# A change to a kernel

A Trainium2 kernel in raw Bass. Each change is traced through the code before it is run; then its result is given, and at the end why.

## The inputs

From the reference program:

~~~python
kernel_name = 'mk_gnn_ffn_d1_gnn_r64_a4e554'
~~~

The reference program's inputs, by name, type and shape:

~~~text
x: float32 [10000, 768]
src: int32 [5000]
dst: int32 [5000]
L0_gnn_W1: float32 [768, 768]
L0_gnn_a_src1: float32 [8, 96]
L0_gnn_a_dst1: float32 [8, 96]
L0_gnn_b1: float32 [768]
L0_gnn_W2: float32 [768, 768]
L0_gnn_a_src2: float32 [1, 768]
L0_gnn_a_dst2: float32 [1, 768]
L0_gnn_b2: float32 [768]
L0_ffn_gate_w: float32 [768, 8]
L0_ffn_w1: float32 [8, 768, 48]
L0_ffn_b1: float32 [8, 1, 48]
L0_ffn_w2: float32 [8, 48, 768]
L0_ffn_b2: float32 [8, 1, 768]
~~~

## The kernel

This version passes the check below. Parts that the changes do not touch are left out, as marked.

~~~python
from contextlib import ExitStack
import concourse.bass as bass
from concourse import mybir
ALU = mybir.AluOpType
ACT = mybir.ActivationFunctionType
AX = mybir.AxisListType
F32 = mybir.dt.float32
F32R = mybir.dt.float32r
BF16 = mybir.dt.bfloat16
I32 = mybir.dt.int32
P = 128
N, D = 10000, 768
E = 5000
KC = D // P
HEADS, HC = 8, 96
HR = P // HEADS
GE = 512
TG = GE // P
ET = -(-E // P)
EP = ET * P
EG = EP // GE
NG = -(-N // GE)
EXPERTS, HID = 8, 48
FH = EXPERTS * HID
# ... lines 25 to 31 stand in the diff
assert HB * P > N and EP % GE == 0 and FH % P == 0 and EXPERTS == HEADS and KC * HR == HC and FC * HR == HID
def wait(eng, sem, value):
    if isinstance(value, int) and value <= 0:
        return
    eng.wait_ge(sem, value)
def carried_wait(eng, passed, sem, value):
    eng.wait_ge(sem, value)
    eng.sem_inc(passed, 1)
class Kit:
    def __init__(self, nc, ctx, phase=""):
        self.nc, self.ctx, self.phase, self.made = nc, ctx, phase, []
    def sb(self, name, shape, dt=F32):
        return self.ctx.enter_context(self.nc.sbuf_tensor(self.phase + name, shape, dt))
    def ps(self, name, shape=(P, 512), dt=F32):
        return self.ctx.enter_context(self.nc.psum_tensor(self.phase + name, list(shape), dt))
    def sem(self, name):
        self.made.append(self.ctx.enter_context(self.nc.semaphore(self.phase + name)))
        return self.made[-1]
# ... lines 50 to 53 left out
    def clear(self):
        with self.nc.Block() as block:
            @block.gpsimd
            def _(pool):
                for sem in self.made:
                    pool.sem_clear(sem)
    def sems(self, name, n):
        return [self.sem(f"{name}{i}") for i in range(n)]
def persistent(k):
    s = {}
    s["ident"] = k.sb("ident", [P, P])
    s["gidx"] = k.sb("gidx", [P, EG * 12], I32)
    s["pos"] = k.sb("pos", [P, EG * 8], I32)
# ... lines 67 to 81 left out
def prepare_edges(nc, a, d, s):
    with ExitStack() as ctx:
# ... lines 84 to 90 left out
        w1raw = k.sb("w1raw", [P, KC, D])
# ... lines 92 to 109 left out
        ones = k.sb("ones", [P, P])
        before = k.sb("before", [P, 2 * P])
# ... lines 112 to 142 left out
        T = [k.ps("p_t0"), k.ps("p_t1")]
# ... lines 144 to 146 left out
        (s_key, s_col, s_w1, s_w2, s_av, s_b, s_iota, s_prep, s_dve, s_oh, s_sorted, s_row, s_rowst, s_win, s_maskst,
         s_pn, s_split, s_id, s_vec, s_hm, s_edge, s_onehot, s_count, s_node, s_total, s_off, s_first,
         s_run, s_table, s_got, s_read, s_last, s_tri, s_own, s_turned, s_out, s_prod, s_colt, s_cols, s_amat, s_vcat,
         s_vsum, s_vsum_out, s_rows, s_lraw, s_mean, s_sq, s_dev, s_rstd, s_ald, s_aldst, s_inh) = [
            k.sem("s_" + n) for n in ("key", "col", "w1", "w2", "av", "b", "iota", "prep", "dve", "oh", "sorted", "row",
# ... lines 152 to 158 left out
        HALF_T = (0, 8 * TG, ET)
# ... lines 160 to 202 left out
        def _(pool):
# ... lines 204 to 241 left out
            for n in range(2):
                pool.wait_ge(s_dev, n + 1)
                cols = slice(HALF_T[n], HALF_T[n + 1])
# ... lines 245 to 387 left out
        def _(pe):
# ... lines 389 to 418 left out
            def tiles(lo, hi):
# ... lines 420 to 474 left out
            pe.transpose(p_row[0:ET, 0:P], col_f[:, 1, :], s["ident"][:]).then_inc(s_row, 1)
            tiles(KC + EARLY + LOOPED + LATE + 2, NT)
        @block.scalar
        def _(act):
            def evict(i):
                wait(act, s_prod, i - 1)
                for h in range(2):
                    act.wait_ge(s_turned, 2 * i + h + 1)
                    act.activation(xcol[:, i % 2, 3 * h:3 * h + 3, :], T[h][:, 0:3 * P].rearrange("p (k j) -> p k j", k=3),
                                   ACT.Copy).then_inc(s_out, 1)
# ... lines 485 to 488 left out
            def tiles(lo, hi):
# ... lines 490 to 496 left out
            for kk in range(KC):
                hi = act.activation(s["w1s"][:, 0, kk, :].rearrange("p (m h r) -> p m h r", h=HEADS, r=HR),
                                    w1raw[:, kk, :].rearrange("p (h m r) -> p m h r", h=HEADS, r=HR), ACT.Copy)
                if kk == 2:
                    tiles(0, 2)
            hi.then_inc(s_split, 1)
            tiles(2, EARLY + 1)
            for u in range(ET // 2):
                act.wait_ge(s_run, u + 1)
                wait(act, s_got, 2 * u - 2)
                act.activation(table[:, u % 2, :], p_run[0:HB, 0:P], ACT.Copy).then_inc(s_table, 1)
                if u % 2 == 1:
                    tiles(EARLY + 1 + u // 2, EARLY + 2 + u // 2)
            tiles(EARLY + 1 + LOOPED, ET + 6)
def gat_layer_1(nc, a, d, s):
    with ExitStack() as ctx:
        k = Kit(nc, ctx, "a_")
        xt = k.sb("xt", [P, 2, 2, KC, GE], F32R)
        raw = k.sb("raw", [P, 2, TG, D])
        ald = k.sb("ald", [P, 2, TG, HEADS])
# ... lines 517 to 523 stand in the diff
        run_sum = k.sb("run_sum", [HEADS, GE + 1])
        expo = k.sb("expo", [HEADS, 2, GE])
        logit, rcp = expo[:, 1, :], run_max[:, 1:GE + 1]
        stage = k.sb("stage", [P, 2, 12], I32)
        pstage = k.sb("pstage", [P, 2, 8], I32)
        stats = k.sb("stats", [P, TG, 2, 6])
        mv = k.sb("mv", [P, TG, 2])
# ... lines 531 to 537 stand in the diff
        bp1 = k.sb("bp1", [P, KC])
        wcol = ab[:].rearrange("p a b g -> p (a b g)")[:, 0:2 * KC * P].rearrange("p (i k j) -> p i k j", i=2, k=KC)
        ones = ab[:].rearrange("p a b g -> p (a b g)")[:, 2 * KC * P:(2 * KC + 1) * P]
        v2 = k.sb("v2", [P, KC, 2])
        v2_sum = k.sb("v2_sum", [P, 2])
        T = [k.ps("p_t0"), k.ps("p_t1")]
        H = [k.ps("p_h0"), k.ps("p_h1")]
        LG, EX, AS, RO = k.ps("p_lg"), k.ps("p_ex"), k.ps("p_as"), k.ps("p_ro")
        raw_in = [k.sems(f"s_raw{w}_", TG) for w in range(2)]
        ald_in, pos_in = k.sems("s_ald", 2), k.sems("s_pos", 2)
# ... lines 548 to 559 stand in the diff
            body(0, 0, True, True)
            with eng.Fori(0, (EG - 4) // 2) as i:
                body(2 * i + 1, 1, True, True)
                body(2 * i + 2, 0, True, True)
            body(EG - 3, (EG - 3) % 2, True, True)
            body(EG - 2, EG % 2, True, False)
            body(EG - 1, (EG - 1) % 2, False, False)
        @block.gpsimd
        def _(pool):
            for n, v in enumerate((-0.5, EPS, -1.0)):
                pool.memset(consts[:, n, :], v)
            pool.memset(ones, 1.0)
            pool.memset(run_max[:, 0:1], 0.0)
            pool.memset(run_sum[:, 0:1], 0.0)
            pool.memset(agg[:, :, GE - 1:GE], 0.0).then_inc(init, 1)
            def rows_in(G, W):
                wait(pool, turned, 8 * G - 8)
                wait(pool, lg_done, G - 1)
                pool.tensor_copy(stage[:, W, :], s["gidx"][:, bass.ds(12 * G, 12)]).then_inc(staged, 1)
                for j in range(TG):
                    carried_wait(pool, passed_p, staged, G + 1)
                    pool.indirect_dma_start(raw[:, W, j, :], None, a["x"],
                                            bass.IndirectOffsetOnAxis(ap=stage[:, W, 4 + j:5 + j], axis=0)).then_inc(raw_in[W][j], 16)
            def logits_in(G, W):
                for j in range(TG):
                    pool.indirect_dma_start(ald[:, W, j, :], None, d["ald"],
                                            bass.IndirectOffsetOnAxis(ap=stage[:, W, 8 + j:9 + j], axis=0)).then_inc(ald_in[W], 16)
            def positions_in(G, W):
                for j in range(2 * TG):
                    pool.indirect_dma_start(pstage[:, W, j:j + 1], None, d["node_pos"],
                                            bass.IndirectOffsetOnAxis(ap=stage[:, W, j:j + 1], axis=0)).then_inc(pos_in[W], 16)
            def positions(G, W):
                pool.wait_ge(pos_in[W], 64 * (G - W) + 128)
                pool.tensor_copy(s["pos"][:, bass.ds(8 * G, 8)], pstage[:, W, :])
            def deviations(G, u):
# ... lines 595 to 597 left out
                pool.tensor_tensor(nmr[:, tl], mv[:, tl, 0], consts[:, 2, :], ALU.mult).then_inc(vv, 1)
# ... lines 599 to 601 left out
                pool.tensor_tensor(nmr[:, tl], nmr[:, tl], rstd[:, tl], ALU.mult).then_inc(ln, 1)
            rows_in(0, 0)
            logits_in(0, 0)
            pool.wait_ge(init, 1)
# ... lines 606 to 614 left out
            def body(g, w, nxt, chain):
# ... lines 616 to 623 left out
                if isinstance(g, int) and g == 0:
# ... lines 625 to 629 left out
        @block.sync
        def _(sp):
            def mask_load(g):
                wait(sp, shifted, g)
                sp.dma_start(mask[:], d["masks"][0, bass.ds(g * GE, GE)].partition_broadcast(HEADS)).then_inc(mask_in, 16)
# ... lines 635 to 653 stand in the diff
                    mask_load(g + 1)
                for m in range(6):
                    if m >= 2:
# ... lines 657 to 671 stand in the diff
            def normalise(G, W, u):
                act.wait_ge(ln, 2 * G + u + 1)
                for j in (2 * u, 2 * u + 1):
                    act.activation(raw[:, W, j, :], raw[:, W, j, :], ACT.Identity,
                                   bias=nmr[:, j:j + 1], scale=rstd[:, j:j + 1]).then_inc(normed, 1)
            def high(G, W, j):
                q = 4 * G + j
                wait(act, h_done, 6 * G - 6)
                for h in range(2):
                    act.wait_ge(turned, 2 * q + h + 1)
                    act.activation(xt[:, W, 0, 3 * h:3 * h + 3, j * P:(j + 1) * P],
                                   T[h][:, 0:3 * P].rearrange("p (k j) -> p k j", k=3), ACT.Copy).then_inc(hi_out, 1)
            def logit_copy(G):
                act.wait_ge(lg_done, G + 1)
                wait(act, ab_ex, 2 * G)
                act.activation(logit, LG[0:HEADS, :], ACT.Copy).then_inc(e_out, 1)
            def exps(G):
                act.wait_ge(shifted, G + 1)
                act.activation(expo[:], expo[:], ACT.Exp).then_inc(exp_done, 1)
            def ab_copy(g, w):
                wait(act, agg_done, 6 * g - 6)
                act.wait_ge(ab_ex, 2 * g + 1)
                act.activation(ab[:, w, 0, :], EX[:], ACT.Copy).then_inc(ab_out, 1)
                act.wait_ge(ab_ex, 2 * g + 2)
                act.activation(ab[:, w, 1, :], LG[:], ACT.Copy).then_inc(ab_out, 1)
            def elu(g, m):
                c = 6 * g + m
                act.wait_ge(agg_done, c + 1)
                wait(act, tail_done, c - 2)
                act.activation(g1[:, m % 3, :], agg[:, m, :], ACT.Relu, bias=negb[:, m:m + 1], scale=-1.0).then_inc(neg_done, 1)
                act.wait_ge(neg_done, c + 1)
                act.activation(g1[:, m % 3, :], g1[:, m % 3, :], ACT.Exp, scale=-1.0).then_inc(elu_done, 1)
            def rows_copy(g, m):
# ... lines 705 to 717 stand in the diff
                for h in range(2):
                    act.wait_ge(w_turned, 2 * i + h + 1)
                    act.activation(wcol[:, i % 2, 3 * h:3 * h + 3, :], T[h][:, 0:3 * P].rearrange("p (k j) -> p k j", k=3),
                                   ACT.Copy).then_inc(w_out, 1)
            act.activation(negb[:], s["b1col"][:], ACT.Copy, scale=-1.0)
            act.activation(bdef[:, 0, :], s["b1col"][:], ACT.Relu)
            act.wait_ge(dflt, 1)
            act.activation(bdef[:, 1, :], bdef[:, 1, :], ACT.Exp).then_inc(dflt, 1)
            for i in range(KC):
                w_evict(i)
# ... lines 728 to 734 stand in the diff
                high(0, 0, 2 * u)
                high(0, 0, 2 * u + 1)
            logit_copy(0)
            normalise(1, 1, 0)
            exps(0)
            for kk in range(KC):
                ins = act.activation(s["w2s"][:, 0, kk, :], s["wraw"][:, kk, :], ACT.Copy)
            ins.then_inc(w2_hi, 1)
            def body(g, w, nxt, chain):
                first = isinstance(g, int) and g == 0
                for m in range(6):
# ... lines 746 to 753 left out
                    if nxt and m < 2:
                        high(g + 1, 1 - w, 2 * m + 1)
                    if nxt and m == 3:
                        logit_copy(g + 1)
# ... lines 758 to 766 stand in the diff
                        normalise(g + 2, w, 0)
# ... lines 768 to 775 stand in the diff
                r = 2 * G + u
                wait(dve, ln, r - 1)
                wait(dve, normed, 4 * G - 4 + 2 * u + 2)
                for j in (2 * u, 2 * u + 1):
                    dve.wait_ge(raw_in[W][j], 8 * (G - W) + 16)
                    for h in range(2):
                        last = dve.bn_stats(stats[:, j, h, :], raw[:, W, j, h * HALF:(h + 1) * HALF])
                last.then_inc(stat, 1)
                carried_wait(dve, passed_v, stat, r + 1)
                dve.bn_aggr(mv[:, 2 * u, :], stats[:, 2 * u, :, :])
                dve.bn_aggr(mv[:, 2 * u + 1, :], stats[:, 2 * u + 1, :, :]).then_inc(mvr, 1)
            def low(G, W, j):
                q = 4 * G + j
                for h in range(2):
                    dve.wait_ge(hi_out, 2 * q + h + 1)
                    v = xt[:, W, :, 3 * h:3 * h + 3, j * P:(j + 1) * P]
                    dve.tensor_tensor(v[:, 1], T[h][:, 0:3 * P].rearrange("p (k j) -> p k j", k=3), v[:, 0].bitcast(F32),
                                      ALU.subtract).then_inc(lo_out, 1)
            STEPS = 6
            def softmax_max(G, W):
                dve.wait_ge(mask_in, 16 * G + 16)
                dve.wait_ge(e_out, G + 1)
                dve.scalar_tensor_tensor(logit, logit, SLOPE, logit, ALU.mult, ALU.max).then_inc(chain_done, 1)
# ... lines 799 to 803 left out
                dve.tensor_tensor(expo[:, 0, :], run_max[:, 0:GE], run_max[:, 1:GE + 1], ALU.subtract).then_inc(chain_done, 1)
                dve.wait_ge(chain_done, STEPS * G + 3)
                dve.tensor_tensor(expo[:, 0, :], expo[:, 0, :], mask[:], ALU.min).then_inc(shifted, 1)
                dve.tensor_copy(run_max[:, 0:1], run_max[:, GE:GE + 1]).then_inc(chain_done, 1)
            def softmax_sum(G):
                dve.wait_ge(exp_done, G + 1)
                dve.wait_ge(chain_done, STEPS * G + 4)
                dve.tensor_tensor_scan(run_sum[:, 1:GE + 1], expo[:, 0, :], expo[:, 1, :], run_sum[:, 0:1],
                                       ALU.mult, ALU.add).then_inc(chain_done, 1)
                dve.wait_ge(chain_done, STEPS * G + 5)
                dve.tensor_scalar(rcp, run_sum[:, 1:GE + 1], 1e-16, None, ALU.add)
                dve.tensor_tensor(expo[:, 0, :], expo[:, 0, :], run_sum[:, 0:GE], ALU.mult).then_inc(chain_done, 1)
                dve.wait_ge(chain_done, STEPS * G + 6)
                dve.tensor_copy(run_sum[:, 0:1], run_sum[:, GE:GE + 1])
                dve.reciprocal(rcp, rcp).then_inc(rz, 1)
                dve.wait_ge(rz, G + 1)
                dve.tensor_tensor(expo[:], expo[:], rcp.unsqueeze(1).broadcast_to([HEADS, 2, GE]),
                                  ALU.mult).then_inc(ab_ready, 1)
            def scan_chunk(g, w, m):
# ... lines 823 to 827 left out
                dve.tensor_tensor(msg[:], H[m % 2][:], ab[:, w, 1, :], ALU.mult).then_inc(msg_done, 1)
                if not (isinstance(g, int) and g == 0 and m == 0):
                    join(g if m else g - 1, (m - 1) % 6)
                wait(dve, g_done, c - 5)
                wait(dve, neg_done, c - 5)
                dve.wait_ge(msg_done, c + 1)
                dve.tensor_tensor_scan(agg[:, m, :], ab[:, w, 0, :], msg[:], agg[:, m, GE - 1:GE],
                                       ALU.mult, ALU.add).then_inc(agg_done, 1)
            def join(g, m):
                c = 6 * g + m
                dve.wait_ge(elu_done, c + 1)
                dve.scalar_tensor_tensor(g1[:, m % 3, :], agg[:, m, :], bp1[:, m:m + 1], g1[:, m % 3, :], ALU.add,
                                         ALU.max).then_inc(g_done, 1)
            dve.tensor_scalar(bp1[:], s["b1col"][:], 1.0, None, ALU.add)
            dve.tensor_scalar(bdef[:, 1, :], s["b1col"][:], 0.0, None, ALU.min).then_inc(dflt, 1)
            dve.wait_ge(dflt, 2)
            dve.scalar_tensor_tensor(bdef[:, 0, :], bdef[:, 1, :], -1.0, bdef[:, 0, :], ALU.add, ALU.add).then_inc(dflt, 1)
            moments(0, 0, 0)
            moments(0, 0, 1)
            dve.wait_ge(w_prod, KC)
            dve.tensor_copy(v2[:], AS[:, 0:2 * KC].rearrange("p (k n) -> p k n", n=2)).then_inc(v2_out, 1)
            for j in range(TG):
                low(0, 0, j)
            dve.wait_ge(init, 1)
# ... lines 852 to 873 left out
        def _(pe):
            def w_turn(i):
                for h in range(2):
                    wait(pe, w_out, 2 * i + h - 1)
# ... lines 878 to 880 left out
                    mm.then_inc(w_turned, 1)
            def w_product(i):
                pe.wait_ge(w_out, 2 * i + 2)
# ... lines 884 to 886 left out
                mm.then_inc(w_prod, 1)
            def turn(G, W, j):
                q = 4 * G + j
                pe.wait_ge(normed, q + 1)
                if isinstance(G, int) and q == 0:
                    pe.wait_ge(w_out, 2 * KC)
                for h in range(2):
                    wait(pe, lo_out, 2 * q + h - 1)
# ... lines 895 to 902 left out
            def logits(G, W):
                pe.wait_ge(lo_out, 8 * G + 8)
# ... lines 905 to 911 left out
                mm.then_inc(lg_done, 1)
            def spread(g):
                pe.wait_ge(ab_ready, g + 1)
                pe.matmul(EX[:], s["headmap"][:], expo[:, 0, :], start=True, stop=True).then_inc(ab_ex, 1)
                pe.matmul(LG[:], s["headmap"][:], expo[:, 1, :], start=True, stop=True).then_inc(ab_ex, 1)
# ... lines 917 to 925 left out
            def tail(g, m):
                c = 6 * g + m
                pe.wait_ge(g_done, c + 1)
                wait(pe, rows_out, c)
                if m == 0:
                    wait(pe, as_out, 2 * g)
# ... lines 932 to 934 left out
                if m == 5:
                    mm.then_inc(as_done, 1)
                for t in range(TG):
                    mm = pe.transpose(RO[:, t * P:(t + 1) * P], g1[:, m % 3, t * P:(t + 1) * P], s["ident"][:])
                mm.then_inc(tail_done, 1)
# ... lines 940 to 944 left out
            pe.wait_ge(init, 1)
            pe.wait_ge(v2_out, 1)
            for m in range(KC):
                mm = pe.matmul(EX[:, 0:2], ones, v2[:, m, :], start=(m == 0), stop=(m == KC - 1))
            mm.then_inc(v2_sum_done, 1)
            pe.wait_ge(dflt, 3)
            for m in range(KC):
                mm = pe.matmul(RO[0:1, 0:2], bdef[:, 0, m:m + 1], v2[:, m, :], start=(m == 0), stop=(m == KC - 1))
            mm.then_inc(dflt, 1)
# ... lines 954 to 956 left out
            pe.wait_ge(v2_ready, 1)
            pe.wait_ge(dflt, 5)
            def body(g, w, nxt, chain):
                for m in range(6):
# ... lines 961 to 970 left out
                    elif not (isinstance(g, int) and g == 0):
# ... lines 972 to 975 left out
            tail(EG - 1, 4)
            tail(EG - 1, 5)
def gat_layer_2(nc, a, d, s):
    with ExitStack() as ctx:
        k = Kit(nc, ctx, "b_")
        xt = k.sb("xt", [P, 2, 2, KC, GE], F32R)
        raw = k.sb("raw", [P, 2, TG, RW])
        dlog = k.sb("dlog", [P, 2, TG])
        lsum = k.sb("lsum", [P, TG])
        lcol = k.sb("lcol", [P, 2, TG])
# ... lines 986 to 988 left out
        run_max = k.sb("run_max", [1, GE + 1])
        run_sum = k.sb("run_sum", [1, GE + 1])
        expo = k.sb("expo", [1, 2, GE])
        ones = k.sb("ones", [1, P])
# ... lines 993 to 998 stand in the diff
        w1raw = weights[:, 0:FC, :].rearrange("p m n -> p (m n)").rearrange("p (k h u) -> p k h u", h=EXPERTS, u=HID)
        w2raw = weights[:, FC:2 * FC, :]
        T = [k.ps("p_t0"), k.ps("p_t1")]
# ... lines 1002 to 1011 stand in the diff
        def groups(eng, body):
            body(0, 0, True, True)
            with eng.Fori(0, (EG - 4) // 2) as i:
                body(2 * i + 1, 1, True, True)
                body(2 * i + 2, 0, True, True)
            body(EG - 3, (EG - 3) % 2, True, True)
            body(EG - 2, EG % 2, True, False)
            body(EG - 1, (EG - 1) % 2, False, False)
        @block.gpsimd
        def _(pool):
# ... lines 1022 to 1035 stand in the diff
            gather(1, 1)
            gather(2, 0)
# ... lines 1038 to 1044 stand in the diff
                                           w1raw[:, kk, :, :].rearrange("p h (m r) -> p m h r", r=HR),
                                           s["f1"][:, 0, kk, :].bitcast(F32).rearrange("p (m h r) -> p m h r", h=EXPERTS, r=HR),
                                           ALU.subtract)
                    for m in range(FC):
                        ins = pool.tensor_tensor(s["f2"][:, 1, m, :], w2raw[:, m, :], s["f2"][:, 0, m, :].bitcast(F32), ALU.subtract)
# ... lines 1050 to 1052 left out
        def _(sp):
            def mask_load(g, w):
                wait(sp, shifted, g - 1)
                sp.dma_start(mask[:, w, :], d["masks"][0:1, bass.ds(g * GE, GE)]).then_inc(mask_in[w], 16)
            mask_load(0, 0)
# ... lines 1058 to 1073 stand in the diff
            sp.wait_ge(dflt, 16)
        @block.scalar
        def _(act):
            def exps(G):
                act.wait_ge(shifted, G + 1)
                act.activation(expo[:], expo[:], ACT.Exp).then_inc(exp_done, 1)
            def decay_copy(G, W):
# ... lines 1081 to 1096 stand in the diff
                if kk == 1:
                    exps(1)
            weigh(1, 1)
            decay_copy(1, 1)
            def body(g, w, nxt, chain):
                for u in range(8):
                    if nxt and 1 <= u <= KC:
                        high(g + 1, 1 - w, u - 1)
                    if chain and u == 4:
                        exps(g + 2)
# ... lines 1107 to 1113 stand in the diff
                                       w1raw[:, kk, :, :].rearrange("p h (m r) -> p m h r", r=HR), ACT.Copy)
                    act.activation(s["f2"][:, 0, :, :], w2raw, ACT.Copy).then_inc(ffn_hi, 1)
            groups(act, body)
        @block.vector
        def _(dve):
# ... lines 1119 to 1125 stand in the diff
                dve.wait_ge(mask_in[W], 8 * (G - W) + 16)
                dve.wait_ge(lg_done, G + 1)
                if not (isinstance(G, int) and G == 0):
                    dve.wait_ge(z_done, G)
                    dve.tensor_copy(run_max[:, 0:1], run_max[:, GE:GE + 1]).then_inc(mc, 1)
                    dve.wait_ge(mc, G)
                dve.tensor_tensor_scan(run_max[:, 1:GE + 1], mask[:, W, :], LG[0:1, :], run_max[:, 0:1],
                                       ALU.min, ALU.max).then_inc(m_done, 1)
                dve.wait_ge(m_done, G + 1)
                wait(dve, back_done, G)
                wait(dve, ex_done, G)
                dve.tensor_tensor(expo[:, 1, :], LG[0:1, :], run_max[:, 1:GE + 1], ALU.subtract)
                dve.tensor_tensor(expo[:, 0, :], run_max[:, 0:GE], run_max[:, 1:GE + 1], ALU.subtract).then_inc(diff, 1)
                dve.wait_ge(diff, G + 1)
                dve.tensor_tensor(expo[:, 0, :], expo[:, 0, :], mask[:, W, :], ALU.min).then_inc(shifted, 1)
            def softmax_sum(G):
                dve.wait_ge(exp_done, G + 1)
                if not (isinstance(G, int) and G == 0):
                    dve.tensor_copy(run_sum[:, 0:1], run_sum[:, GE:GE + 1]).then_inc(zc, 1)
                    dve.wait_ge(zc, G)
                dve.tensor_tensor_scan(run_sum[:, 1:GE + 1], expo[:, 0, :], expo[:, 1, :], run_sum[:, 0:1],
                                       ALU.mult, ALU.add).then_inc(z_done, 1)
            def columns(G, W):
                dve.wait_ge(back_done, G + 1)
                wait(dve, weighted, 4 * G - 4)
                wait(dve, rz_done, 2 * G - 2)
                dve.tensor_copy(cols[:, W, :, :], LG[:, 0:2 * TG].rearrange("p (n t) -> p n t", n=2)).then_inc(cols_out, 1)
            def reciprocals(G, W):
                dve.wait_ge(cols_out, G + 1)
                wait(dve, row_out, 8 * G - 8)
                dve.tensor_scalar(rz[:, W, :], cols[:, W, 1, :], 1e-16, None, ALU.add).then_inc(rz_done, 1)
                dve.wait_ge(rz_done, 2 * G + 1)
                dve.reciprocal(rz[:, W, :], rz[:, W, :]).then_inc(rz_done, 1)
            def scan_chunk(G, W, kk):
                c = 6 * G + kk
                if kk == 0:
                    dve.wait_ge(decay_out, G + 1)
                dve.wait_ge(turned, c + 1)
                wait(dve, hi_out, c - 5)
                wait(dve, lo_out, c - 5)
                wait(dve, agg_done, c - 5)
                dve.tensor_tensor_scan(agg[:, kk, :], decay[:, W, :], T[kk % 2][:], agg[:, kk, GE - 1:GE],
                                       ALU.mult, ALU.add).then_inc(agg_done, 1)
            def low(G, W, kk):
                dve.wait_ge(hi_out, 6 * G + kk + 1)
                dve.tensor_tensor(xt[:, W, 1, kk, :], agg[:, kk, :], xt[:, W, 0, kk, :].bitcast(F32),
                                  ALU.subtract).then_inc(lo_out, 1)
            def unit_rows(g, w, u):
# ... lines 1174 to 1177 left out
                if h == 0:
                    wait(dve, st[t % 2], 16 * (2 * g + t // 2))
                half = slice(h * HALF, (h + 1) * HALF)
                dve.scalar_tensor_tensor(rows[:, t % 2, half], ROW[u % 4][:, 0:HALF], rz[:, w, t:t + 1], bias[:, half],
                                         ALU.mult, ALU.add).then_inc(row_out, 1)
            dve.wait_ge(init, 1)
            logit_columns(0, 0)
# ... lines 1185 to 1201 stand in the diff
                if chain:
                    logit_columns(g + 2, w)
                for u in range(8):
                    if nxt and 2 <= u <= KC + 1:
# ... lines 1206 to 1209 left out
                    if chain:
                        if u == 2:
                            softmax_max(g + 2, w)
                        if u == 4:
                            softmax_sum(g + 2)
                        if u == 6:
                            columns(g + 2, w)
# ... lines 1217 to 1220 left out
        def _(pe):
            def logits(G, W):
                pe.wait_ge(lcol_done, G + 1)
                wait(pe, cols_out, G)
                for t in range(TG):
# ... lines 1226 to 1251 stand in the diff
                                       stop=kk == KC - 1 and i == 2)
                mm.then_inc(unit_done, 1)
            logits(0, 0)
            back(0)
            for kk in range(KC):
# ... lines 1257 to 1263 stand in the diff
                    if nxt and u < KC:
                        turn(g + 1, 1 - w, u)
                    if chain and u == 1:
                        logits(g + 2, w)
                    if chain and u == 5:
                        back(g + 2)
            groups(pe, body)
def moe_ffn(nc, a, d, s, out):
    with ExitStack() as ctx:
        k = Kit(nc, ctx, "f_")
        xt = k.sb("xt", [P, 2, 2, KC, GE], F32R)
        x1 = k.sb("x1", [P, 2, TG, D])
        raw = s["wraw"][:, 0:TG, :]
        res = k.sb("res", [P, TG, D])
        hid = k.sb("hid", [P, FC, GE])
        hs = k.sb("hs", [P, 2, FC, GE], F32R)
        stage = k.sb("stage", [P, 2, TG], I32)
# ... lines 1281 to 1286 left out
        graw = k.sb("graw", [P, KC, EXPERTS])
        gate = k.sb("gate", [P, KC, 2, EXPERTS], F32R)
        sel = k.sb("sel", [2 * EXPERTS, EXPERTS])
# ... lines 1290 to 1296 left out
        lg = k.sb("lg", [P, TG, EXPERTS])
# ... lines 1298 to 1307 left out
        T = [k.ps("p_t0"), k.ps("p_t1")]
# ... lines 1309 to 1311 left out
        raw_in, st = k.sems("s_raw", TG), k.sems("s_st", TG)
        x_in = [k.sems(f"s_x{w}_", TG) for w in range(2)]
        (passed_p, passed_v, staged, init, added, stat, mvr, vv, pw, ln, normed, turned, hi_out, lo_out, router_done, lg16_out,
         sums_done, dv, gap_done, tanh_done, comb_done, ct_done, ct_out, ce_done, h_done, gelu_done, scaled, hhi, hlo,
         unit_done, row_out, small_in, consts) = [
            k.sem("s_" + n) for n in ("passed_p", "passed_v", "staged", "init", "added", "stat", "mvr", "vv", "pw", "ln", "normed", "turned",
# ... lines 1318 to 1332 left out
        def _(sp):
# ... lines 1334 to 1339 left out
            for h in range(EXPERTS):
                sp.dma_start(b1[h * HR:(h + 1) * HR, :], a["L0_ffn_b1"][h, 0, :].rearrange("(m r) -> r m", r=HR),
                             allow_slow_non_contiguous=True).then_inc(small_in, 16)
            for n in range(3):
                sp.dma_start(b2raw[32 * n:32 * n + EXPERTS, :], a["L0_ffn_b2"][:, 0, :]).then_inc(small_in, 16)
            for n in (0, 2):
                sp.dma_start(spread_f[32 * n:32 * n + EXPERTS, :], s["headmap"][:]).then_inc(small_in, 16)
            for t in range(TG):
                load(1, 1, t)
            def body(g, w, more):
                if isinstance(g, int) and g == NG - 1:
                    for t in range(TG):
                        sp.wait_ge(st[t], 16 * (NG - 1))
                for t in range(TG):
# ... lines 1354 to 1356 left out
                    sp.dma_start(out[rows_of(g, t), :], res[:, t, :]).then_inc(st[t], 16)
# ... lines 1358 to 1362 left out
            for t in range(TG):
                sp.wait_ge(st[t], 16 * NG)
        @block.gpsimd
        def _(pool):
# ... lines 1367 to 1374 left out
            pool.affine_select(out=sel[:], in_=sel[:], compare_op=ALU.not_equal, fill=1.0, base=0,
                               pattern=[[-1, EXPERTS]], channel_multiplier=1).then_inc(init, 1)
            pool.wait_ge(init, 1)
            pool.affine_select(out=sel[:], in_=sel[:], compare_op=ALU.not_equal, fill=1.0, base=-EXPERTS,
                               pattern=[[-1, EXPERTS]], channel_multiplier=1).then_inc(init, 1)
            def group(G, W):
                wait(pool, ln, 2 * G)
                pool.tensor_copy(stage[:, W, :], s["pnode"][:, bass.ds(TG * G, TG)]).then_inc(staged, 1)
# ... lines 1383 to 1411 left out
        def _(act):
            def normalise(G, W, t):
                act.wait_ge(ln, 2 * G + t // 2 + 1)
                act.activation(raw[:, t, :], x1[:, W, t, :], ACT.Identity, bias=nmr[:, t // 2, t % 2:t % 2 + 1],
                               scale=rstd[:, t // 2, t % 2:t % 2 + 1]).then_inc(normed, 1)
# ... lines 1417 to 1475 left out
        def _(dve):
# ... lines 1477 to 1535 left out
            def scale(g, m):
# ... lines 1537 to 1542 left out
            def residual(g, w, u):
# ... lines 1544 to 1547 left out
                cols = slice(h * HALF, (h + 1) * HALF)
# ... lines 1549 to 1586 left out
        def _(pe):
            def turn(G, h):
                t = h // 2
                pe.wait_ge(normed, 4 * G + t + 1)
                wait(pe, lo_out, 8 * G + h - 1)
# ... lines 1592 to 1595 left out
            def router(G, W):
                pe.wait_ge(lo_out, 8 * G + 8)
                wait(pe, scaled, 3 * G)
# ... lines 1599 to 1627 left out
            def unit(g, u, chunks):
                t, h = u // 2, u % 2
                cols = slice(h * HALF, (h + 1) * HALF)
# ... lines 1631 to 1645 left out
            pe.wait_ge(init, 2)
# ... lines 1647 to 1671 left out
def build(nc, *arrays):
    names = _INS
    a = dict(zip(names, arrays))
    out = arrays[len(names)]
    d = {
        "sorted_dst": nc.dram_tensor("sorted_dst", (EP + 2, 1), F32, kind="Internal").ap(),
        "masks": nc.dram_tensor("edge_masks", (1, EP), F32, kind="Internal").ap(),
# ... lines 1679 to 1685 stand in the diff
        s = persistent(Kit(nc, ctx))
        prepare_edges(nc, a, d, s)
        with ExitStack() as layers:
            s["w2s"] = Kit(nc, layers).sb("w2s", [P, 2, KC, D], F32R)
# ... lines 1690 to 1693 left out
_INS = ["x", "src", "dst", "L0_gnn_W1", "L0_gnn_a_src1", "L0_gnn_a_dst1", "L0_gnn_b1", "L0_gnn_W2", "L0_gnn_a_src2",
        "L0_gnn_a_dst2", "L0_gnn_b2", "L0_ffn_gate_w", "L0_ffn_w1", "L0_ffn_b1", "L0_ffn_w2", "L0_ffn_b2"]
_OUTS = [((N, D), "float32")]
def kernel(**inputs):
# ... lines 1698 to 1703 left out
    for name in _INS:
        arr = _np.ascontiguousarray(inputs[name])
        arrays[f"in_{name}_dram"] = arr
        args.append(nc.dram_tensor(f"in_{name}_dram", arr.shape, _mybir.dt.from_np(arr.dtype), kind="ExternalInput").ap())
    for i, (shape, dtype) in enumerate(_OUTS):
        dt = _mybir.dt.from_np(_np.dtype(dtype))
        args.append(nc.dram_tensor(f"out_{i}_dram", shape, dt, kind="ExternalOutput").ap())
# ... lines 1711 to 1713 left out
~~~

## The check

Each version is built for the chip and then run in the instruction-level simulator with its race detector on. The run must end, and the outputs must be finite and agree with the reference within bounds. A version can fail by a data race, a semaphore race, a deadlock, NaN or inf, wrong values, a read of memory that it has not written, or a refusal by the build. The simulator fills memory that was never written with NaN and refuses most reads of bytes that still belong to an earlier tile. The race detector takes semaphore waits and drains, with what follows from them, as order. Queue order serves between TensorE's matmuls and transposes, except in the row-tile case below; on another engine it does not order a compute instruction's write after an earlier compute instruction's read, whatever the distance. It also counts as data races, when nothing orders them, two engines on one PSUM bank and 32-partition quadrant, reads included; two matmuls from different row tiles of one tiling mode into one bank and quadrant; and two Pool instructions in which different Q7 cores both read or both write the same 16 partitions, the cores being counted from each operand's start partition. A wait on an engine's compute instruction covers its earlier compute instructions. Most reads of SBUF or PSUM bytes last written under another tensor's name are refused, padding included.

## Change 1, to the kernel above

~~~diff
--- before.py
+++ after.py
@@ -25,7 +25,8 @@
 FC = FH // P
 HB = 80
 HALF = D // 2
-RW = D + 1
+RW = D + 3
+COL = [3 + (m + 1) % KC * P for m in range(KC)]
 SLOPE = 0.2
 EPS = 1e-5
 BIG = 3e38
@@ -517,7 +518,7 @@
         msg = k.sb("msg", [P, GE])
         agg = k.sb("agg", [P, KC, GE])
         g1 = k.sb("g1", [P, 3, GE])
-        rows = k.sb("rows", [P, 2, TG, P])
+        rows = k.sb("rows", [P, 2, TG, P + 2])
         ab = k.sb("ab", [P, 2, 2, GE])
         mask = k.sb("mask", [HEADS, GE])
         run_max = k.sb("run_max", [HEADS, GE + 1])
@@ -531,7 +532,6 @@
         rstd = k.sb("rstd", [P, TG])
         nmr = k.sb("nmr", [P, TG])
         consts = k.sb("consts", [P, 3, 2])
-        logit2 = k.sb("logit2", [P, TG, 2])
         bdef = k.sb("bdef", [P, 3, KC])
         ldef = k.sb("ldef", [1, 2])
         negb = k.sb("negb", [P, KC])
@@ -548,12 +548,12 @@
         st = k.sems("s_st", 2)
         (passed_p, passed_v, staged, init, stat, mvr, vv, pw, ln, normed, turned, hi_out, lo_out, lg_done, e_out, chain_done,
          shifted, exp_done, rz, ab_ready, ab_ex, ab_out, h_done, msg_done, agg_done, neg_done, elu_done,
-         g_done, tail_done, rows_out, as_done, as_out, st_as, dflt, w_turned, w_out, w_prod, v2_out, v2_sum_done, v2_ready,
+         g_done, tail_done, rows_out, as_done, as_out, dflt, w_turned, w_out, w_prod, v2_out, v2_sum_done, v2_ready,
          w2_hi, mask_in) = [
             k.sem("s_" + n) for n in ("passed_p", "passed_v", "staged", "init", "stat", "mvr", "vv", "pw", "ln", "normed",
                                       "turned", "hi", "lo", "lg", "e", "chain",
                                       "shifted", "exp", "rz", "ab", "ab_ex", "ab_out", "h", "msg", "agg", "neg", "elu", "g", "tail", "rows",
-                                      "as", "as_out", "st_as", "dflt", "w_turned", "w_out", "w_prod", "v2_out", "v2_sum",
+                                      "as", "as_out", "dflt", "w_turned", "w_out", "w_prod", "v2_out", "v2_sum",
                                       "v2_ready", "w2_hi", "mask")]
         block = k.block()
         def groups(eng, body):
@@ -635,19 +635,18 @@
             def row_store(g, m):
                 c = 6 * g + m
                 sp.wait_ge(rows_out, c + 1)
-                sp.dma_start(d["layer1"][bass.ds(g * GE, GE), m * P:(m + 1) * P].rearrange("(t p) j -> p t j", p=P),
-                             rows[:, m % 2, :, :]).then_inc(st[m % 2], 16)
-            def logit_store(g):
-                sp.wait_ge(as_out, 2 * g + 2)
-                sp.dma_start(d["layer1"][bass.ds(g * GE, GE), D:D + 1].rearrange("(t p) o -> p t o", p=P), logit2[:, :, 0:1],
-                             allow_slow_non_contiguous=True).then_inc(st_as, 16)
-                sp.dma_start(d["dst_logit"][bass.ds(g * GE, GE), :].rearrange("(t p) o -> p t o", p=P), logit2[:, :, 1:2],
-                             allow_slow_non_contiguous=True).then_inc(st_as, 16)
+                extra = 0
+                if m == KC - 1:
+                    extra = 2
+                sp.dma_start(d["layer1"][bass.ds(g * GE, GE), COL[m] - extra:COL[m] + P].rearrange("(t p) j -> p t j", p=P),
+                             rows[:, m % 2, :, 2 - extra:2 + P]).then_inc(st[m % 2], 16)
             mask_load(0)
             sp.wait_ge(dflt, 5)
-            sp.dma_start(d["layer1"][EP:EP + 1, 0:D].rearrange("o (m p) -> p (o m)", p=P), bdef[:, 0, :], allow_slow_non_contiguous=True).then_inc(dflt, 16)
-            sp.dma_start(d["layer1"][EP:EP + 1, D:D + 1], ldef[:, 0:1]).then_inc(dflt, 16)
-            sp.dma_start(d["dst_logit"][EP:EP + 1, :], ldef[:, 1:2]).then_inc(dflt, 16)
+            sp.dma_start(d["layer1"][EP:EP + 1, 3 + P:RW].rearrange("o (m p) -> p (o m)", p=P), bdef[:, 0, 0:KC - 1],
+                         allow_slow_non_contiguous=True).then_inc(dflt, 16)
+            sp.dma_start(d["layer1"][EP:EP + 1, 3:3 + P].rearrange("o (m p) -> p (o m)", p=P), bdef[:, 0, KC - 1:KC],
+                         allow_slow_non_contiguous=True).then_inc(dflt, 16)
+            sp.dma_start(d["layer1"][EP:EP + 1, 1:3], ldef[:]).then_inc(dflt, 16)
             def body(g, w, nxt, chain):
                 first = isinstance(g, int) and g == 0
                 if nxt:
@@ -657,15 +656,11 @@
                         row_store(g, m - 2)
                     elif not first:
                         row_store(g - 1, m + 4)
-                        if m == 1:
-                            logit_store(g - 1)
             groups(sp, body)
             row_store(EG - 1, 4)
             row_store(EG - 1, 5)
-            logit_store(EG - 1)
             for w in range(2):
                 sp.wait_ge(st[w], 16 * 3 * EG)
-            sp.wait_ge(st_as, 32 * EG)
             sp.wait_ge(dflt, 53)
         @block.scalar
         def _(act):
@@ -705,13 +700,13 @@
                 c = 6 * g + m
                 act.wait_ge(tail_done, c + 1)
                 wait(act, st[m % 2], 16 * (3 * g + m // 2))
-                act.activation(rows[:, m % 2, :, :], RO[:].rearrange("p (t j) -> p t j", t=TG), ACT.Identity,
+                act.activation(rows[:, m % 2, :, 2:2 + P], RO[:].rearrange("p (t j) -> p t j", t=TG), ACT.Identity,
                                bias=consts[:, 2, 0:1]).then_inc(rows_out, 1)
             def logit2_copy(g):
                 act.wait_ge(as_done, g + 1)
-                wait(act, st_as, 32 * g)
+                wait(act, st[1], 16 * (3 * g + 2))
                 for n in range(2):
-                    act.activation(logit2[:, :, n], AS[:, 0:2 * TG].rearrange("p (t n) -> p t n", n=2)[:, :, n], ACT.Identity,
+                    act.activation(rows[:, 1, :, 1 - n], AS[:, 0:2 * TG].rearrange("p (t n) -> p t n", n=2)[:, :, n], ACT.Identity,
                                    bias=v2_sum[:, n:n + 1]).then_inc(as_out, 1)
             def w_evict(i):
                 wait(act, w_prod, i - 1)
@@ -728,7 +723,8 @@
             act.wait_ge(v2_sum_done, 1)
             act.activation(v2_sum[:], EX[:, 0:2], ACT.Copy, scale=-1.0).then_inc(v2_ready, 1)
             act.wait_ge(dflt, 4)
-            act.activation(ldef[:], RO[0:1, 0:2], ACT.Copy).then_inc(dflt, 1)
+            act.activation(ldef[:, 1:2], RO[0:1, 0:1], ACT.Copy)
+            act.activation(ldef[:, 0:1], RO[0:1, 1:2], ACT.Copy).then_inc(dflt, 1)
             act.wait_ge(init, 1)
             for u in range(2):
                 normalise(0, 0, u)
@@ -758,9 +754,9 @@
                     if m >= 2:
                         rows_copy(g, m - 2)
                     elif not first:
-                        rows_copy(g - 1, m + 4)
                         if m == 1:
                             logit2_copy(g - 1)
+                        rows_copy(g - 1, m + 4)
                     if nxt and m == 3:
                         exps(g + 1)
                     if chain and m == 4:
@@ -768,8 +764,8 @@
             groups(act, body)
             elu(EG - 1, 5)
             rows_copy(EG - 1, 4)
+            logit2_copy(EG - 1)
             rows_copy(EG - 1, 5)
-            logit2_copy(EG - 1)
         @block.vector
         def _(dve):
             def moments(G, W, u):
@@ -993,6 +989,7 @@
         cols = k.sb("cols", [P, 2, 2, TG])
         rz = k.sb("rz", [P, 2, TG])
         stage = k.sb("stage", [P, 2, 8], I32)
+        width = k.sb("width", [P, 2, TG], I32)
         bias = k.sb("bias", [P, D])
         rows = k.sb("rows", [P, 2, D])
         weights, w2s = s["wraw"], s["w2s"]
@@ -1002,10 +999,10 @@
         LG, EX = k.ps("p_lg"), k.ps("p_ex")
         ROW = [k.ps(f"p_row{i}") for i in range(4)]
         raw_in, st, mask_in = k.sems("s_raw", 2), k.sems("s_st", 2), k.sems("s_mask", 2)
-        (passed_p, staged, init, lsum_done, lcol_done, lg_done, mc, m_done, diff, shifted, exp_done, z_done, zc, back_done, cols_out,
+        (passed_p, passed_e, scaled, staged, init, lsum_done, lcol_done, lg_done, mc, m_done, diff, shifted, exp_done, z_done, zc, back_done, cols_out,
          rz_done, ex_done, decay_out, weighted, turned, agg_done, hi_out, lo_out, unit_done, row_out, bias_in, dflt, ffn_in,
          ffn_hi, ffn_lo) = [
-            k.sem("s_" + n) for n in ("passed_p", "staged", "init", "lsum", "lcol", "lg", "mc", "m", "diff", "shifted", "exp", "z",
+            k.sem("s_" + n) for n in ("passed_p", "passed_e", "scaled", "staged", "init", "lsum", "lcol", "lg", "mc", "m", "diff", "shifted", "exp", "z",
                                       "zc", "back", "cols", "rz", "ex", "decay", "weighted", "turned", "agg", "hi", "lo", "unit",
                                       "row", "bias", "dflt", "ffn_in", "ffn_hi", "ffn_lo")]
         block = k.block()
@@ -1022,14 +1019,21 @@
             pool.memset(run_max[:, 0:1], 0.0)
             pool.memset(run_sum[:, 0:1], 0.0)
             pool.memset(ones[:], 1.0)
+            pool.memset(width[:, 0, :], RW)
+            pool.memset(width[:, 1, :], 1)
             pool.memset(agg[:, :, GE - 1:GE], 0.0).then_inc(init, 1)
+            pool.wait_ge(init, 1)
             def gather(g, w):
                 wait(pool, turned, 6 * g - 6)
-                pool.tensor_copy(stage[:, w, :], s["pos"][:, bass.ds(8 * g, 8)]).then_inc(staged, 1)
+                pool.tensor_copy(stage[:, w, TG:2 * TG], s["pos"][:, bass.ds(8 * g + TG, TG)])
+                pool.tensor_tensor(stage[:, w, 0:TG], s["pos"][:, bass.ds(8 * g, TG)], width[:, 0, :], ALU.mult).then_inc(scaled, 1)
+                carried_wait(pool, passed_p, scaled, g + 1)
+                pool.tensor_tensor(stage[:, w, 0:TG], stage[:, w, 0:TG], width[:, 1, :], ALU.add).then_inc(staged, 1)
                 carried_wait(pool, passed_p, staged, g + 1)
                 for j in range(TG):
-                    pool.indirect_dma_start(dlog[:, w, j:j + 1], None, d["dst_logit"],
+                    pool.indirect_dma_start(dlog[:, w, j:j + 1], None, d["layer1"].rearrange("e (c o) -> (e c) o", o=1),
                                             bass.IndirectOffsetOnAxis(ap=stage[:, w, j:j + 1], axis=0)).then_inc(raw_in[w], 16)
+                for j in range(TG):
                     pool.indirect_dma_start(raw[:, w, j, :], None, d["layer1"],
                                             bass.IndirectOffsetOnAxis(ap=stage[:, w, 4 + j:5 + j], axis=0)).then_inc(raw_in[w], 16)
             gather(0, 0)
@@ -1038,7 +1042,7 @@
             def body(g, w, nxt, chain):
                 if not isinstance(g, int) or g < EG - 3:
                     gather(g + 3, 1 - w)
-                if isinstance(g, int) and g == 0:
+                if isinstance(g, int) and g == EG - 3:
                     pool.wait_ge(ffn_hi, 1)
                     for kk in range(KC):
                         pool.tensor_tensor(s["f1"][:, 1, kk, :].rearrange("p (m h r) -> p m h r", h=EXPERTS, r=HR),
@@ -1058,16 +1062,17 @@
             mask_load(1, 1)
             sp.dma_start(bias[:], a["L0_gnn_b2"].partition_broadcast(P)).then_inc(bias_in, 16)
             sp.dma_start(d["layer2"][EP, :], a["L0_gnn_b2"]).then_inc(dflt, 16)
-            for h in range(EXPERTS):
-                sp.dma_start(w1raw[:, :, h, :], a["L0_ffn_w1"][h].rearrange("(k p) u -> p k u", p=P)).then_inc(ffn_in, 16)
-                sp.dma_start(w2raw[h * HR:(h + 1) * HR, :, :],
-                             a["L0_ffn_w2"][h].rearrange("(m r) n -> r m n", r=HR)).then_inc(ffn_in, 16)
             def body(g, w, nxt, chain):
                 if chain:
                     mask_load(g + 2, w)
                 for t in range(TG):
                     sp.wait_ge(row_out, 8 * g + 2 * t + 2)
                     sp.dma_start(d["layer2"][bass.ds(g * GE + t * P, P), :], rows[:, t % 2, :]).then_inc(st[t % 2], 16)
+                if isinstance(g, int) and g == 0:
+                    for h in range(EXPERTS):
+                        sp.dma_start(w1raw[:, :, h, :], a["L0_ffn_w1"][h].rearrange("(k p) u -> p k u", p=P)).then_inc(ffn_in, 16)
+                        sp.dma_start(w2raw[h * HR:(h + 1) * HR, :, :],
+                                     a["L0_ffn_w2"][h].rearrange("(m r) n -> r m n", r=HR)).then_inc(ffn_in, 16)
             groups(sp, body)
             for w in range(2):
                 sp.wait_ge(st[w], 16 * 2 * EG)
@@ -1081,16 +1086,16 @@
                 wait(act, agg_done, 6 * G - 6)
                 act.wait_ge(ex_done, G + 1)
                 act.activation(decay[:, W, :], EX[:], ACT.Copy).then_inc(decay_out, 1)
-            def weigh(G, W):
+            def weigh(G, W, tiles=range(TG)):
                 act.wait_ge(cols_out, G + 1)
-                for t in range(TG):
-                    act.activation(raw[:, W, t, 0:D], raw[:, W, t, 0:D], ACT.Copy, scale=cols[:, W, 0, t:t + 1]).then_inc(weighted, 1)
+                for t in tiles:
+                    act.activation(raw[:, W, t, 3:RW], raw[:, W, t, 3:RW], ACT.Copy, scale=cols[:, W, 0, t:t + 1]).then_inc(weighted, 1)
             def high(G, W, kk):
                 act.wait_ge(agg_done, 6 * G + kk + 1)
                 wait(act, unit_done, 8 * G - 8)
                 act.activation(xt[:, W, 0, kk, :], agg[:, kk, :], ACT.Copy).then_inc(hi_out, 1)
             exps(0)
-            weigh(0, 0)
+            weigh(0, 0, range(2))
             decay_copy(0, 0)
             for kk in range(KC):
                 high(0, 0, kk)
@@ -1107,7 +1112,7 @@
                     if chain and u == 7:
                         decay_copy(g + 2, w)
                         weigh(g + 2, w)
-                if isinstance(g, int) and g == 0:
+                if isinstance(g, int) and g == EG - 3:
                     act.wait_ge(ffn_in, 16 * 2 * EXPERTS)
                     for kk in range(KC):
                         act.activation(s["f1"][:, 0, kk, :].rearrange("p (m h r) -> p m h r", h=EXPERTS, r=HR),
@@ -1119,7 +1124,7 @@
             def logit_columns(G, W):
                 dve.wait_ge(raw_in[W], 64 * (G - W) + 128)
                 wait(dve, lg_done, G - 1)
-                dve.tensor_tensor(lsum[:], raw[:, W, :, D], dlog[:, W, :], ALU.add).then_inc(lsum_done, 1)
+                dve.tensor_tensor(lsum[:], raw[:, W, :, 2], dlog[:, W, :], ALU.add).then_inc(lsum_done, 1)
                 dve.wait_ge(lsum_done, G + 1)
                 dve.scalar_tensor_tensor(lcol[:, W, :], lsum[:], SLOPE, lsum[:], ALU.mult, ALU.max).then_inc(lcol_done, 1)
             def softmax_max(G, W):
@@ -1185,17 +1190,22 @@
             softmax_max(0, 0)
             softmax_sum(0)
             columns(0, 0)
+            dve.wait_ge(cols_out, 1)
+            for t in (2, 3):
+                dve.tensor_scalar(raw[:, 0, t, 3:RW], raw[:, 0, t, 3:RW], cols[:, 0, 0, t:t + 1], None, ALU.mult).then_inc(weighted, 1)
             reciprocals(0, 0)
             logit_columns(1, 1)
             for kk in range(KC):
                 scan_chunk(0, 0, kk)
                 if kk == 0:
                     softmax_max(1, 1)
+                if kk == 3:
+                    softmax_sum(1)
+                if kk == 5:
+                    columns(1, 1)
                 if kk >= 1:
                     low(0, 0, kk - 1)
             low(0, 0, KC - 1)
-            softmax_sum(1)
-            columns(1, 1)
             reciprocals(1, 1)
             dve.wait_ge(bias_in, 16)
             def body(g, w, nxt, chain):
@@ -1226,26 +1236,29 @@
                     mm = pe.transpose(LG[0:1, t * P:(t + 1) * P], lcol[:, W, t:t + 1], s["ident"][:])
                 mm.then_inc(lg_done, 1)
             def back(G):
-                pe.wait_ge(z_done, G + 1)
-                wait(pe, decay_out, G)
-                pe.matmul(EX[:], ones[:], expo[:, 0, :], start=True, stop=True).then_inc(ex_done, 1)
+                carried_wait(pe, passed_e, z_done, G + 1)
                 for t in range(TG):
                     pe.transpose(LG[:, t:t + 1], expo[:, 1, t * P:(t + 1) * P], s["ident"][0:1, 0:1])
                 for t in range(TG):
                     mm = pe.transpose(LG[:, TG + t:TG + t + 1], run_sum[:, 1 + t * P:1 + (t + 1) * P], s["ident"][0:1, 0:1])
                 mm.then_inc(back_done, 1)
+                wait(pe, decay_out, G)
+                pe.matmul(EX[:], ones[:], expo[:, 0, :], start=True, stop=True).then_inc(ex_done, 1)
             def turn(G, W, kk):
                 pe.wait_ge(weighted, 4 * G + 4)
                 wait(pe, agg_done, 6 * G + kk - 1)
                 for t in range(TG):
-                    mm = pe.transpose(T[kk % 2][:, t * P:(t + 1) * P], raw[:, W, t, kk * P:(kk + 1) * P], s["ident"][:])
+                    mm = pe.transpose(T[kk % 2][:, t * P:(t + 1) * P], raw[:, W, t, COL[kk]:COL[kk] + P], s["ident"][:])
                 mm.then_inc(turned, 1)
             def unit(g, w, u):
                 t, h = u // 2, u % 2
-                if u == 0:
+                start = isinstance(g, int) and g == 0 and u == 0
+                if u == 0 and not start:
                     pe.wait_ge(lo_out, 6 * g + 6)
                 wait(pe, row_out, 8 * g + u - 3)
                 for kk in range(KC):
+                    if start:
+                        pe.wait_ge(lo_out, kk + 1)
                     for i, (x, y) in enumerate(((0, 0), (1, 0), (0, 1))):
                         mm = pe.matmul(ROW[u % 4][:, 0:HALF], xt[:, w, x, kk, t * P:(t + 1) * P],
                                        w2s[:, y, kk, h * HALF:(h + 1) * HALF], start=kk == 0 and i == 0,
@@ -1257,7 +1270,8 @@
                 turn(0, 0, kk)
                 if kk == 0:
                     logits(1, 1)
-            back(1)
+                if kk == 4:
+                    back(1)
             def body(g, w, nxt, chain):
                 for u in range(8):
                     unit(g, w, u)
@@ -1679,7 +1693,6 @@
         "node_pos": nc.dram_tensor("node_pos", (HB * P, 1), I32, kind="Internal").ap(),
         "ald": nc.dram_tensor("target_logits", (EP, HEADS), F32, kind="Internal").ap(),
         "layer1": nc.dram_tensor("layer1", (EP + 1, RW), F32, kind="Internal").ap(),
-        "dst_logit": nc.dram_tensor("dst_logit", (EP + 1, 1), F32, kind="Internal").ap(),
         "layer2": nc.dram_tensor("layer2", (EP + 1, D), F32, kind="Internal").ap(),
     }
     with ExitStack() as ctx:
~~~

### Trace

1. The diff in order.
   - RW becomes 771 and COL becomes [131, 259, 387, 515, 643, 3].
   - Layer 1: `rows` is 130 wide per tile; `logit2` and `st_as` go. The stores use COL, with two extra columns at m=5. Default-row stores, `logit2_copy` and `ldef` are altered, and `logit2_copy` moves before `rows_copy(.,5)`.
   - Layer 2: `width`, `scaled` and `passed_e` are new. Gather offsets are computed on Pool, and FFN loads and splits come later. `weigh(0)` is split between ACT and DVE, and `softmax_sum(1)`, `columns(1,1)` and `back(1)` come earlier. `back` reorders its matmul, `turn` uses COL, and `unit(0,.,0)` waits per chunk. `dst_logit` goes.

2. Do the columns agree? m=0..4 write 131..258 up to 643..770. m=5 writes COL[5]-2=1 to 130 from `rows[:, 1, :, 0:130]`. `logit2_copy` puts n=0 (source) in rows column 1 and n=1 (target) in column 0, so DRAM column 2 is source and column 1 is target. `raw[:, W, :, 2]` reads source, and dlog reads index row*771+1, the target. `turn` reads the matching COL. The default row has `bdef` 0..4 in 3+128..770 (640 elements), `bdef` 5 in 3..130, and `ldef` in 1:3 with [0]=RO[1] (target) and [1]=RO[0] (source). These agree.

3. Column 0 of layer1: does anything write it? No printed store does. The full-row gather copies it into `raw[..., 0]`. Compute reads index 2, 3:771 and COL slices only; dlog index residue is 1. A NaN in column 0 is therefore moved by DMA but reaches no compute instruction and no output. The remaining risk is a refusal of the DMA read itself; nothing printed shows one.

4. Reuse of `rows[:,1]`. `logit2_copy(g)` waits `st[1]` for 16*(3g+2): g=0 gives 32, the stores m=1 and 3; g=9 gives 464. Those are issued in body g at m=3 and m=5 on SP, before the copy in body g+1. `row_store(g,5)` waits rows_out 6g+6 from the activation after both logit copies on ACT, and that wait covers them. The last group runs rows_copy 4, logit2, rows_copy 5, the same way.

5. Could the reordered `logit2_copy` deadlock? It needs as_done g+1 from `tail(g,5)`, which waits rows_out 6g+5, given by rows_copy(g,4) issued earlier on ACT, and `g_done`, whose `elu` was needed before too. as_out is still two per group, and PE still waits 2g before the next AS write. The dflt total stays 5+48=53; only the second ldef activation increments, and it covers the first.

6. Gather arithmetic. The largest index is 5120*771+1=3,947,521, below 2^24, so it is exact even in fp32, and in bounds for 5121*771 rows. `width` is memset before `init`, and Pool waits init 1. The multiply increments scaled to g+1 and is awaited before the in-place add; staged g+1 then covers the copy of the other half. No printed line waits on `passed_p`, so its second increment per gather meets nothing.

7. Does the stage rewrite meet older offset reads? gather(2,0) waits turned 6. Turning group 0 requires the weighing, which follows cols_out and the full raw_in[0] count of 128. All eight DMAs of gather(0) have landed by then, dlog included. The middle case g=5 waits 24, groups 0..3; g=9 waits 48, groups 0..7. Issue order of dlog versus raw changes no total: 8*16=128 per group.

8. Split weighing. ACT increments twice and DVE twice; `turn(0,.)` needs 4. Could ACT's `weigh(1,1)` fill the count? ACT first passes `high(0,0,0)`, which needs agg_done 1, hence turned 1, hence weighted 4. So no. The DVE operations are tensor_scalar on SBUF with a [P,1] fp32 pointer, legal, and cols_out 1 precedes the read. `columns(2,0)` waits weighted 4 before overwriting cols. gather(2,0) rewrites raw[0] only after turned 6.

9. Prologue by hand. DVE scans chunk 0, then softmax_max(1) needs PE `logits(1,1)`, issued after turn 0, with lcol_done 2 already on the way. ACT does high 0, high 1 and exps(1). DVE scans 1, 2, 3 (turns 1..3 need agg at most 2), then softmax_sum(1) needs exp_done 2: met. PE turn 4 needs agg_done 3; back(1) needs z_done 2, met after scan 3. DVE scan 4 needs turned 5, given before back(1). PE turn 5 needs agg_done 4. Scan 5 runs and columns(1,1) needs back_done 2. The EX matmul needs decay_out 1, from decay_copy(0,0), which needed only ex_done 1. No cycle.

10. Banks and operands after `back` reorders. back_done no longer covers the EX matmul. Who overwrites expo next? softmax_max(2) waits both back_done 2 and ex_done 2, so expo[:,0] is safe. run_sum is rewritten in softmax_sum after that wait. LG is written by back(1) after z_done 2, hence after softmax_max(1)'s reads; columns(1) precedes logits(2) through cols_out 2. EX is guarded by decay_out G: back(g+2) at u=5 needs decay_copy(g+1), issued in body g-1 or in the prologue.

11. `unit(0,0,0)` waits lo_out kk+1 before chunk kk; each low followed its high, so both halves exist. After kk=5 the wait reached 6, which serves u=1..7. Other groups keep 6g+6, for example 60 at g=9.

12. FFN move. SP issues 16 loads after body 0; ACT waits 256 at g=7, Pool waits ffn_hi 1 there. EG=10, so body 7 is called with a plain integer and is seen once on each engine. Pool gathers 3..9 come from bodies 0..6, so its wait at 7 blocks no gather. Layer-1 stores and layer-2 gathers lie in separate blocks. The growth is 32 bytes net in layer 1 and 96 in layer 2, small.

13. Every order and count examined closes. The riskiest new access is the full-row gather over the never-written column 0; it is harmless to values because compute starts at column 2. A strict refusal there would be G. The forecast is a pass with that reservation.

Verdict before the run: it passes the check (chance of passing: 70 in 100).

### Result

The version produced NaN or inf.

~~~text
NonfiniteError: layer1 has 128 nan elements, 0.12970168612191957% of the runs that the gather moves
~~~

## Trying a fix

Step 3 found it: column 0 of layer1 has no writer. A raw gather moves 128 rows of 771; 128 of 98,688 elements is the 0.1297% of the message. Dropping that column, by `RW = D + 2` and every position one lower, leaves nothing unwritten to move.

~~~diff
--- before.py
+++ after.py
@@ -26,6 +26,6 @@
 HB = 80
 HALF = D // 2
-RW = D + 3
-COL = [3 + (m + 1) % KC * P for m in range(KC)]
+RW = D + 2
+COL = [2 + (m + 1) % KC * P for m in range(KC)]
 SLOPE = 0.2
 EPS = 1e-5
@@ -643,9 +643,9 @@
             mask_load(0)
             sp.wait_ge(dflt, 5)
-            sp.dma_start(d["layer1"][EP:EP + 1, 3 + P:RW].rearrange("o (m p) -> p (o m)", p=P), bdef[:, 0, 0:KC - 1],
+            sp.dma_start(d["layer1"][EP:EP + 1, 2 + P:RW].rearrange("o (m p) -> p (o m)", p=P), bdef[:, 0, 0:KC - 1],
                          allow_slow_non_contiguous=True).then_inc(dflt, 16)
-            sp.dma_start(d["layer1"][EP:EP + 1, 3:3 + P].rearrange("o (m p) -> p (o m)", p=P), bdef[:, 0, KC - 1:KC],
+            sp.dma_start(d["layer1"][EP:EP + 1, 2:2 + P].rearrange("o (m p) -> p (o m)", p=P), bdef[:, 0, KC - 1:KC],
                          allow_slow_non_contiguous=True).then_inc(dflt, 16)
-            sp.dma_start(d["layer1"][EP:EP + 1, 1:3], ldef[:]).then_inc(dflt, 16)
+            sp.dma_start(d["layer1"][EP:EP + 1, 0:2], ldef[:]).then_inc(dflt, 16)
             def body(g, w, nxt, chain):
                 first = isinstance(g, int) and g == 0
@@ -1021,5 +1021,5 @@
             pool.memset(ones[:], 1.0)
             pool.memset(width[:, 0, :], RW)
-            pool.memset(width[:, 1, :], 1)
+            pool.memset(width[:, 1, :], 0)
             pool.memset(agg[:, :, GE - 1:GE], 0.0).then_inc(init, 1)
             pool.wait_ge(init, 1)
@@ -1090,5 +1090,5 @@
                 act.wait_ge(cols_out, G + 1)
                 for t in tiles:
-                    act.activation(raw[:, W, t, 3:RW], raw[:, W, t, 3:RW], ACT.Copy, scale=cols[:, W, 0, t:t + 1]).then_inc(weighted, 1)
+                    act.activation(raw[:, W, t, 2:RW], raw[:, W, t, 2:RW], ACT.Copy, scale=cols[:, W, 0, t:t + 1]).then_inc(weighted, 1)
             def high(G, W, kk):
                 act.wait_ge(agg_done, 6 * G + kk + 1)
@@ -1125,5 +1125,5 @@
                 dve.wait_ge(raw_in[W], 64 * (G - W) + 128)
                 wait(dve, lg_done, G - 1)
-                dve.tensor_tensor(lsum[:], raw[:, W, :, 2], dlog[:, W, :], ALU.add).then_inc(lsum_done, 1)
+                dve.tensor_tensor(lsum[:], raw[:, W, :, 1], dlog[:, W, :], ALU.add).then_inc(lsum_done, 1)
                 dve.wait_ge(lsum_done, G + 1)
                 dve.scalar_tensor_tensor(lcol[:, W, :], lsum[:], SLOPE, lsum[:], ALU.mult, ALU.max).then_inc(lcol_done, 1)
@@ -1193,5 +1193,5 @@
             dve.wait_ge(cols_out, 1)
             for t in (2, 3):
-                dve.tensor_scalar(raw[:, 0, t, 3:RW], raw[:, 0, t, 3:RW], cols[:, 0, 0, t:t + 1], None, ALU.mult).then_inc(weighted, 1)
+                dve.tensor_scalar(raw[:, 0, t, 2:RW], raw[:, 0, t, 2:RW], cols[:, 0, 0, t:t + 1], None, ALU.mult).then_inc(weighted, 1)
             reciprocals(0, 0)
             logit_columns(1, 1)
~~~

The six stores now cover 0..769: m=5 writes 0..129, the others 130..769, and the default row is filled likewise. Target is column 0, source column 1, and the flat offset is row*770+0. No semaphore count moves and `raw` shrinks. A position missed in the shift could show as wrong values; the later part of layer 2, which the stopped run may not have reached, could hold a second fault. Chance of passing: 85 in 100.

The patched version passed the check.

The pass confirms that no unwritten element of `layer1` is moved and that the shifted positions agree; the patched version was not run on a chip. It cures the fault by removing the spare column. With `width[:, 1, :]` set to 0, the in-place add leaves the offsets unchanged; its wait on `scaled` is still needed as long as the add stands, since the add reads what the multiply wrote. Storing a value in column 0 was another place to mend. No hunk was tested alone.

## Why change 1 failed

The deciding rule comes from the check and the message: unwritten memory is NaN, and the finiteness test covers what a gather moves, used or not. Before the change, `RW = D + 1` left no gap, since `m * P` filled columns 0..767 and `logit_store` column 768.

On a chip the code points to no harm from the failing version. Its compute reads only column 2, `3:RW` and the `COL` slices, and the target logit is read at residue 1.

The trace in hindsight. Step 3 found the exact column and then closed it wrongly: "A NaN in column 0 is therefore moved by DMA but reaches no compute instruction and no output." That is true of the compute, but the check also fails a version for NaN or for a read of memory it has not written, and a gather is a read of its DRAM source. The full-row source of width `RW`, set beside stores that began at column 1, was enough to forecast the failure.

"nothing printed shows one" treated the absence of a known refusal as safety. Step 13 repeated this and kept only a refusal as the reservation, although unwritten bytes are NaN and a NaN failure was the other candidate.

The counts of the other steps hold on a recount: 464 in step 4, 53 in step 5, 3,947,521 in step 6, and 32 and 96 bytes in step 12.

To carry over. When a row layout gains padding, compare the union of all stored columns with the full width that each gather moves. Under this check an unwritten column fails at the DMA even if no instruction uses it.
